# A change to a kernel

A Trainium2 kernel in raw Bass. Each change is traced through the code before it is run; then its result is given, and at the end why.

## The inputs

From the reference program:

~~~python
kernel_name = 'mk_seq_postln_d1_jaxref_r4_360aa1'
_drawn_inputs = setup_inputs
def setup_inputs(seed: int=0):
    np.random.seed(seed)
    _w = jnp.asarray
    def _L0_attn_setup():
        import math
        import jax, jax.numpy as jnp
        import numpy as np
        EPS_SUM = 1e-07
        EPS_NORM = 1e-12
        def _l2norm(x, axis):
            n = jnp.sqrt(jnp.sum(x * x, axis=axis, keepdims=True))
            return x / jnp.maximum(n, EPS_NORM)
        key = jax.random.key(seed)
        ks = jax.random.split(key, 5)
        b, N, C = (4, 1024, 256)
        x = jax.random.normal(ks[0], (b, N, C), dtype=jnp.float32)
        Wqkv = jax.random.normal(ks[1], (C, 3 * C), dtype=jnp.float32) / math.sqrt(C)
        bqkv = jax.random.normal(ks[2], (3 * C,), dtype=jnp.float32) * 0.01
        Wln = jax.random.normal(ks[3], (C, C), dtype=jnp.float32) / math.sqrt(C)
        bln = jax.random.normal(ks[4], (C,), dtype=jnp.float32) * 0.01
        return {'x': x, 'Wqkv': Wqkv, 'bqkv': bqkv, 'Wln': Wln, 'bln': bln}
    _L0_attn_in = _L0_attn_setup()
    def _L0_ffn_setup():
        import jax, jax.numpy as jnp
        import numpy as np
        B, S, D = (4, 1024, 256)
        E, H = (16, 128)
        key = jax.random.key(seed)
        k0, k1, k2, k3 = jax.random.split(key, 4)
        std = 1.0 / np.sqrt(D)
        input_tensor = jax.random.normal(k0, (B, S, D), dtype=jnp.float32)
        expert_sel = jax.random.normal(k1, (E, D), dtype=jnp.float32) * std
        keys = jax.random.normal(k2, (E, D, H), dtype=jnp.float32) * std
        values = jax.random.normal(k3, (E, H, D), dtype=jnp.float32) * (1.0 / np.sqrt(E * H))
        return {'input_tensor': input_tensor, 'expert_sel': expert_sel, 'keys': keys, 'values': values}
    _L0_ffn_in = _L0_ffn_setup()
    _d = {'L0_attn_x': _L0_attn_in['x'], 'L0_attn_Wqkv': _L0_attn_in['Wqkv'], 'L0_attn_bqkv': _L0_attn_in['bqkv'], 'L0_attn_Wln': _L0_attn_in['Wln'], 'L0_attn_bln': _L0_attn_in['bln'], 'L0_ffn_expert_sel': _L0_ffn_in['expert_sel'], 'L0_ffn_keys': _L0_ffn_in['keys'], 'L0_ffn_values': _L0_ffn_in['values']}
    _x0 = _d['L0_attn_x']
    _d['L0_attn_x'] = jax.random.normal(jax.random.fold_in(jax.random.key(seed), 1), (8, 1024, 256), dtype=_x0.dtype)
    del _x0
    return _d
def setup_inputs(seed=0):
    import zlib
    import numpy as np
    out = dict(_drawn_inputs(seed))
    spreads = {}
    factors = {'L0_attn_bln': 8.0}
    for name, (base, spread) in spreads.items():
        noise = np.random.default_rng([zlib.crc32(name.encode()), seed]).standard_normal(out[name].shape)
        drawn = base * np.exp(spread * noise) if base else spread * noise
        out[name] = jnp.asarray(drawn.astype(out[name].dtype))
    for name, factor in factors.items():
        out[name] = (out[name] * factor).astype(out[name].dtype)
    return out
~~~

## The kernel

This version passes the check below. Parts that the changes do not touch are left out, as marked.

~~~python
from contextlib import ExitStack
import concourse.bass as bass
from concourse import mybir
F32 = mybir.dt.float32
F32R = mybir.dt.float32r
ALU = mybir.AluOpType
ACT = mybir.ActivationFunctionType
AX_X = mybir.AxisListType.X
P = 128
B, N, C = 8, 1024, 256
E, H = 16, 128
M = C // P
T = N // P
GT = 4
GN = GT * P
G = T // GT
STEPS = G * E
LAG = 1
LOW = 32
EPS_SUM = 1e-7
EPS_NORM = 1e-12
EPS_LN = 1e-5
LIFT = 2.0 ** 20
WPIECES = 8
WPIECE = 2 * M * E * H // WPIECES
LOOP = dict(
    plan={
        0: [("QT", 2)], 1: [("ZA", 0), ("ZA", 1), ("QT", 3)], 2: [("ZN", 0), ("Y", 4)], 3: [("ZN", 1)], 4: [("Y", 5)],
        5: [("Y", 6), ("XT", 4)], 6: [("Y", 7), ("XT", 5)], 7: [("XT", 6), ("QK", 0)],
        8: [("XT", 7), ("QK", 1)], 9: [("GG", 0)], 10: [("QK", 2), ("GG", 1), ("LG", 1)], 11: [("QK", 3)],
        12: [("GG", 2), ("QK", 4)], 13: [("GG", 3)], 14: [("QK", 5)], 15: [("GG", 4), ("QK", 6)],
        16: [("GG", 5)], 17: [("ZA", 0), ("ZA", 1), ("QK", 7)], 18: [("GG", 6)], 19: [("KS", 0), ("ZN", 0), ("GG", 7)],
        20: [("ZN", 1)], 21: [("KV", 0), ("QT", 0)], 22: [("QT", 1)], 23: [("Y", 0)],
        24: [("Y", 1), ("XT", 0)], 25: [("Y", 2), ("XT", 1)], 26: [("Y", 3)], 27: [("XT", 2), ("XT", 3)],
        29: [("LG", 0)],
    },
    split_xT={4: 0, 9: 1}, split_x={5: 0, 10: 1, 13: 2, 16: 3},
# ... lines 38 to 40 left out
FIRST = dict(
# ... lines 42 to 52 left out
LAST = dict(plan={1: [("ZA", 0), ("ZA", 1), ("ZN", 0), ("ZN", 1)]}, split_xT={}, split_x={}, bias_x={}, scale_q={},
            gpsimd_xT=(), gpsimd_x=())
LAST_STEPS = 3
RING_KINDS = ("QT", "Y", "XT", "LG", "KS", "KV")
FIRST_STEP = min(FIRST["split_xT"])
SETUP_STEPS = (5, 8, 9, 10)
SIGMOID_STEP = 20
PIECE_STEPS = ((-1, 9), (-1, 17), (-1, 20), (0, 0), (0, 2), (0, 3), (0, 5), (0, 7))
PIECE_LO_STEPS = ((-1, 10), (-1, 18), (-1, 21), (0, 1), (0, 3), (0, 4), (0, 6), (0, 8))
PIECE_LOADS = ((-1, 11), (-1, 19), (-1, 24), (0, 1), (0, 3), (0, 4))
def batch_offset(kind, a):
    if kind in ("Y", "XT"):
        return int(a < GT)
    if kind == "QT":
        return int(a < T // 4)
    if kind == "LG":
        return 1 - a
    return 1
def schedule(it):
    if isinstance(it, int) and (it < 0 or it == B):
        return FIRST if it < 0 else LAST
    return LOOP
def stages(it, s):
    out = []
    for kind, a in schedule(it)["plan"].get(s, ()):
        if kind in ("ZA", "ZN"):
            g = 0 if s >= E else -1
            if 0 <= G * it + g < G * B:
                out.append((kind, a, g))
        elif 0 <= it + batch_offset(kind, a) < B:
            out.append((kind, a, batch_offset(kind, a)))
    return out
def ring_uses():
    return [(it, s, kind, a, off) for it in range(-1, B + 1) for s in range(STEPS)
            if not (it < 0 and s < FIRST_STEP) for kind, a, off in stages(it, s) if kind in RING_KINDS]
RING = ring_uses()
RING_AT = {u[:4]: n for n, u in enumerate(RING)}
def build_program(nc, x, xT, wqk, wvT, wln, b_qk, b_v, b_ln, esel, keys, values, ident_in, out):
    with ExitStack() as ctx:
        def sb(name, shape, dt=F32):
            return ctx.enter_context(nc.sbuf_tensor(name, shape, dt))
        def bank(name):
            return ctx.enter_context(nc.psum_tensor(name, [P, 512], F32))
        def sem(name):
            return ctx.enter_context(nc.semaphore(name))
# ... lines 98 to 106 left out
        ones = sb("ones", [P, P])
        eps_ln = sb("eps_ln", [P, 1])
        x_raw = sb("x_raw", [P, T, C])
        xT_raw = sb("xT_raw", [P, M, GN])
        xT_h, xT_l = sb("xT_h", [P, G, M, GN], F32R), sb("xT_l", [P, G, M, GN], F32R)
        x_h, x_l = sb("x_h", [P, 2, C], F32R), sb("x_l", [P, 2, C], F32R)
        qk = sb("qk", [P, 2 * C])
# ... lines 114 to 120 left out
        k2_total, k4_total = sb("k2_total", [P, C]), sb("k4_total", [P, C])
        col_sums = sb("col_sums", [P, 4, 2])
        col_norm, col_scale = sb("col_norm", [P, M, 2]), sb("col_scale", [P, M, 2])
        gT_h, gT_l = k2_h, k2_l
        kvw_h, kvw_l = sb("kvw_h", [P, M, C], F32R), sb("kvw_l", [P, M, C], F32R)
        qT_h, qT_l = sb("qT_h", [P, 2, 2, M, P], F32R), sb("qT_l", [P, 2, 2, M, P], F32R)
        y = sb("y", [P, 2, C])
        y_stats, y_mv = sb("y_stats", [P, 2, 6]), sb("y_mv", [P, 2, 2])
        y_std, y_rstd = sb("y_std", [P, 2]), sb("y_rstd", [P, 2])
        kvw = y
        x1 = sb("x1", [P, T, C])
        x1T_h, x1T_l = sb("x1T_h", [P, G, M, GN], F32R), sb("x1T_l", [P, G, M, GN], F32R)
        sel = sb("sel", [E, GN])
        sel_rows = sb("sel_rows", [P, E // 4, GN])
        sel_all = sb("sel_all", [P, 2, GN])
        gated = sb("gated", [P, GN])
        gated_h, gated_l = sb("gated_h", [P, 2, GN], F32R), sb("gated_l", [P, 2, GN], F32R)
        w_room = sb("w_room", [P, WPIECE])
        z = sb("z", [P, 2, 2, C])
        z_stats, z_mv = sb("z_stats", [P, 2, 2, 6]), sb("z_mv", [P, 2, 2, 2])
        z_std, z_rstd, z_shift = (sb(n, [P, 2, 2]) for n in ("z_std", "z_rstd", "z_shift"))
        w_stage = [w_room[:], z[:].rearrange("p a t c -> p (a t c)")]
        wqk_raw = x1[:, 0:4, :].rearrange("p (m a) c -> p m a c", m=M)
        wvT_raw, wln_raw = x1[:, 4:6, :], x1[:, 6:8, :]
        wqk_flat = wqk_raw.rearrange("p m a c -> p (m a) c")
        wqk_hi_flat = wqk_h[:].rearrange("p m (a c) -> p (m a) c", a=2)
        wqk_lo_flat = wqk_l[:].rearrange("p m (a c) -> p (m a) c", a=2)
        minus_mean, bias_mean = sb("minus_mean", [P, 2 * M]), sb("bias_mean", [P, 2])
        bqk_raw = sel_all[:, 0].rearrange("p (a c) -> p a c", a=2)
        bln_raw = y[:, 1]
        bv_col = sb("bv_col", [P, M])
        bv_wide = y[:, 0].rearrange("p (m n) -> p m n", m=M)
        table_ahead = sb("table_ahead", [P, 2])
        esel_raw = sb("esel_raw", [P, M, E])
        up_bank = [bank("up_bank0"), bank("up_bank1")]
        down_bank = [bank("down_bank0"), bank("down_bank1")]
        qk_bank, g_bank = bank("qk_bank"), bank("g_bank")
        ring_bank = [bank("ring_bank0"), bank("ring_bank1")]
        (w_qk_in, w_v_in, w_ln_in, bias_in, small_in) = map(sem, (
            "w_qk_in", "w_v_in", "w_ln_in", "bias_in", "small_in"))
        piece_in = [sem("piece_in0"), sem("piece_in1")]
        piece_hi, piece_lo = sem("piece_hi"), sem("piece_lo")
        (constants_set, wqk_summed, wqk_mean_set, wqk_hi, wqk_lo, bias_summed, bias_mean_set, qk_bias_set,
         bv_spread, wvl_made, wvl_hi, wvl_lo, esel_hi, esel_lo, bvl_made, bvl_copied, out_bias_set) = map(sem, (
             "constants_set", "wqk_summed", "wqk_mean_set", "wqk_hi", "wqk_lo", "bias_summed",
             "bias_mean_set", "qk_bias_set", "bv_spread", "wvl_made", "wvl_hi", "wvl_lo", "esel_hi",
             "esel_lo", "bvl_made", "bvl_copied", "out_bias_set"))
        x_in, xT_in = [sem("x_in0"), sem("x_in1")], sem("xT_in")
        xT_hi, xT_lo = sem("xT_hi"), sem("xT_lo")
        x_hi, x_lo, x_biased = map(sem, ("x_hi", "x_lo", "x_biased"))
        (qk_projected, qk_biased, q_squared, k_squared, q_fourth, k_eps, k_scaled, k_hi, k_fourth, k_lo,
         k_summed, k4_summed, g_added) = map(sem, (
             "qk_projected", "qk_biased", "q_squared", "k_squared", "q_fourth", "k_eps", "k_scaled",
             "k_hi", "k_fourth", "k_lo", "k_summed", "k4_summed", "g_added"))
        (q_lifted, q_rooted, q_floored, q_max, q_scale_set, g_hi, g_lo, cols_summed, cols_copied,
         cols_rooted, cols_inverted, kv_projected, cols_scaled) = map(sem, (
             "q_lifted", "q_rooted", "q_floored", "q_max", "q_scale_set", "g_hi", "g_lo", "cols_summed",
             "cols_copied", "cols_rooted", "cols_inverted", "kv_projected", "cols_scaled"))
        kv_summed, kv_hi, kv_lo = map(sem, ("kv_summed", "kv_hi", "kv_lo"))
        q_scaled = sem("q_scaled")
        q_transposed, qT_hi, qT_lo = map(sem, ("q_transposed", "qT_hi", "qT_lo"))
        (y_projected, y_added, y_stated, y_aggregated, y_rooted, y_inverted, x1_made, x1_transposed,
         x1T_hi, x1T_lo) = map(sem, (
             "y_projected", "y_added", "y_stated", "y_aggregated", "y_rooted", "y_inverted", "x1_made",
             "x1_transposed", "x1T_hi", "x1T_lo"))
        logits_made, logits_low, logits_summed, sel_made = map(sem, (
            "logits_made", "logits_low", "logits_summed", "sel_made"))
        rows_in = [sem("rows_in%d" % j) for j in range(4)]
        sel_spread, up_made, gate_applied, gated_hi, gated_lo, down_made = map(sem, (
            "sel_spread", "up_made", "gate_applied", "gated_hi", "gated_lo", "down_made"))
        last_out_made = sem("last_out_made")
        last_half_made = sem("last_half_made")
        (z_added, z_stated, z_aggregated, z_rooted, z_inverted, z_shift_made, out_made) = map(sem, (
            "z_added", "z_stated", "z_aggregated", "z_rooted", "z_inverted",
            "z_shift_made", "out_made"))
        stored = [sem("stored0"), sem("stored1")]
        stood = sem("stood")
        spread_ready = sem("spread_ready")
        def tile(b, t):
            return b * T + (t + 1)
        def pair(b, p):
            return b * (T // 2) + (p + 1)
        def half(b, h):
            return b * G + (h + 1)
        def out_pair(it, goff, p):
            return it * (2 * G) + (goff * 2 + p + 1)
        def at_least(eng, sm, count):
            if not isinstance(count, int) or count > 0:
                eng.wait_ge(sm, count)
        def stand_at(eng, sm, count):
            at_least(eng, sm, count)
            if not isinstance(count, int):
                eng.sem_inc(stood, 1)
        def ring_place(it, s, kind, a):
            rep = it if isinstance(it, int) else 1
            n = RING_AT[(rep, s, kind, a)]
            if n < 2:
                return ring_bank[n % 2], None, 0
            pit, ps, pkind, pa, poff = RING[n - 2]
            b = it + (pit - rep) + poff
            read = {"QT": lambda: (qT_lo, pair(b, pa)), "Y": lambda: (y_added, tile(b, pa)),
                    "XT": lambda: (x1T_lo, tile(b, pa)), "LG": lambda: (logits_summed, half(b, pa)),
                    "KS": lambda: (cols_copied, b + 1), "KV": lambda: (kv_summed, b * M + M)}[pkind]()
            return (ring_bank[n % 2],) + read
        def ring_of(it, s, kind, a):
            rep = it if isinstance(it, int) else 1
            return ring_bank[RING_AT[(rep, s, kind, a)] % 2]
        def planned(it, s, kinds):
            return [(k, a, off) for k, a, off in stages(it if isinstance(it, int) else 1, s) if k in kinds]
        def transposed_first(planned_stages):
            return sorted(planned_stages, key=lambda stage: stage[0] != "XT")
        def has(it, off, lo=0):
            return not isinstance(it, int) or lo <= it + off < B
        def run(eng, step):
            for s in range(FIRST_STEP, STEPS):
                step(-1, s)
            for s in range(STEPS):
                step(0, s)
            for it in range(1, B):
                for s in range(STEPS):
                    step(it, s)
            for s in range(LAST_STEPS):
                step(B, s)
        def it_is(it, s, first):
            return isinstance(it, int) and it < 0 and s == first
        def first_iteration(it):
            return isinstance(it, int) and it < 0
        def qk_bank_of(it, t):
            return up_bank[1] if first_iteration(it) and t % 2 else qk_bank
        def qk_of(it, t):
            return gated if first_iteration(it) and t % 2 else qk
        def x_h_of(it, i):
            return gated_h[:, :, 0:C] if first_iteration(it) and i % 2 else x_h[:]
        def x_l_of(it, i):
            return gated_l[:, :, 0:C] if first_iteration(it) and i % 2 else x_l[:]
        def last_iteration(it):
            return isinstance(it, int) and it == B
        def step_exists(it, s, lag=0):
            return not isinstance(it, int) or 0 <= it * STEPS + s - lag < B * STEPS
        def step_no(it, s, lag=0):
            return it * STEPS + (s - lag)
# ... lines 262 to 265 left out
        def piece(i, part):
            flat = (keys_flat, vals_flat)[i % 2]
            return flat[part][:, (i // 2) * WPIECE:(i // 2 + 1) * WPIECE]
        def first_group(it, g):
            return isinstance(it, int) and it == 0 and g == 0
        block = ctx.enter_context(nc.Block())
        @block.sync
        def _(sp):
            def load_half(it, h):
                at_least(sp, xT_lo, half(it + 1, h) - 1)
                sp.dma_start(xT_raw[:], xT[it + 1, :, h]).then_inc(xT_in, 16)
                at_least(sp, y_added, tile(it, GT * h + GT - 1))
                sp.dma_start(x_raw[:, GT * h:GT * h + GT],
                             x_dram[it + 1, :, GT * h:GT * h + GT]).then_inc(x_in[h], 16)
            def load_piece(i):
                src = (keys, values)[i % 2]
                sp.dma_start(w_stage[i % 2], src[:, (i // 2) * WPIECE:(i // 2 + 1) * WPIECE]
                             ).then_inc(piece_in[i % 2], 16)
            def store_pair(it, goff, p):
                if last_iteration(it):
                    sp.wait_ge(out_made, 2 * out_pair(it, goff, -1) + p + 1)
                    sp.wait_ge(last_out_made, p + 1)
                else:
                    at_least(sp, out_made, 2 * out_pair(it, goff, p))
                g = goff % G
                b = it + (goff - g) // G
                t = GT * g + 2 * p
                sp.dma_start(out_dram[b, :, t:t + 2], z[:, p]).then_inc(stored[p], 16)
            def move_rows(it, off, g):
                stand_at(sp, sel_made, half(it + off, g))
                at_least(sp, sel_spread, (it + off) * STEPS + g * E)
                for j in (1, 2, 3, 0):
                    sp.dma_start(sel_rows[0:P:32, j], sel[j:E:4, :]).then_inc(rows_in[j], 16)
            sp.dma_start(wqk_raw, wqk).then_inc(w_qk_in, 16)
            sp.dma_start(xT_raw[:], xT[0, :, 0]).then_inc(xT_in, 16)
            sp.dma_start(bqk_raw, b_qk.partition_broadcast(P)).then_inc(bias_in, 16)
            sp.dma_start(x_raw[:, 0:GT], x_dram[0, :, 0:GT]).then_inc(x_in[0], 16)
            sp.dma_start(wvT_raw, wvT).then_inc(w_v_in, 16)
            sp.dma_start(wln_raw, wln).then_inc(w_ln_in, 16)
            for dst, src in ((bln_raw, b_ln.partition_broadcast(P)), (bv_col[:], b_v), (esel_raw[:], esel),
                             (ident[:], ident_in)):
                sp.dma_start(dst, src).then_inc(small_in, 16)
            load_half(-1, 1)
            for i in range(2):
                load_piece(i)
            def step(it, s):
                if isinstance(it, int) and (it, s) in PIECE_LOADS:
                    i = 2 + PIECE_LOADS.index((it, s))
                    sp.wait_ge(piece_lo, i - 1)
                    load_piece(i)
                if s == 0 and has(it, 1):
                    load_half(it, 0)
                if s == 7 and has(it, 1) and not (isinstance(it, int) and it < 0):
                    load_half(it, 1)
                for kind, a, off in planned(it, s, ("LG", "ZN")):
                    if kind == "LG":
                        move_rows(it, off, a)
                    else:
                        store_pair(it, off, a)
            run(sp, step)
            for p in range(2):
                sp.wait_ge(stored[p], 16 * G * B)
        @block.gpsimd
        def _(pool):
            nc.gpsimd.memset(ones[:], 1.0).then_inc(constants_set, 1)
            nc.gpsimd.memset(eps_ln[:], EPS_LN).then_inc(constants_set, 1)
            nc.gpsimd.memset(esel_h[:].bitcast(F32), 0.0).then_inc(constants_set, 1)
            nc.gpsimd.memset(esel_hl[:].bitcast(F32), 0.0).then_inc(constants_set, 1)
            for s in range(FIRST_STEP, STEPS):
                if FIRST["split_x"].get(s - 1) in FIRST["gpsimd_x"]:
                    i = FIRST["split_x"][s - 1]
                    pool.wait_ge(x_hi, i + 1)
                    nc.gpsimd.tensor_tensor(x_l_of(-1, i), x_raw[:, 2 * i:2 * i + 2], x_h_of(-1, i).bitcast(F32),
                                            ALU.subtract).then_inc(x_lo, 1)
                if FIRST["split_xT"].get(s - 1) in FIRST["gpsimd_xT"]:
                    h = FIRST["split_xT"][s - 1]
                    pool.wait_ge(xT_hi, h + 1)
                    nc.gpsimd.tensor_tensor(xT_l[:, h], xT_raw[:], xT_h[:, h].bitcast(F32),
                                            ALU.subtract).then_inc(xT_lo, 1)
                for kind, t, off in planned(-1, s - 1, ("QK",)):
                    if t > 0:
                        pool.wait_ge(k_fourth, tile(0, t))
                        pool.wait_ge(k4_summed, tile(0, t - 1))
                        nc.gpsimd.tensor_tensor(k4_total[:], k4_total[:], k4[:], ALU.add).then_inc(k4_summed, 1)
            def spread_group(grp):
                for e in range(E):
                    stand_at(pool, gate_applied, grp * E + (e - 1))
                    i, j = divmod(e, 4)
                    if e == 0:
                        stand_at(pool, sel_made, grp + 1)
                        row = sel[0:1, :]
                    else:
                        if e <= 4:
                            stand_at(pool, rows_in[j], grp * 16 + 16)
                        row = sel_rows[32 * i:32 * i + 1, j]
                    nc.gpsimd.partition_broadcast(sel_all[:, e % 2], row, P).then_inc(sel_spread, 1)
            pool.wait_ge(qk_bias_set, 2)
            nc.gpsimd.partition_broadcast(sel_all[:, 1, 0:P], ones[0:1, :], P).then_inc(spread_ready, 1)
            pool.wait_ge(spread_ready, 1)
            spread_group(0)
            for grp in range(1, B * G):
                spread_group(grp)
        @block.scalar
        def _(act):
            def copy(dst, src, **kw):
                return nc.scalar.activation(dst, src, ACT.Copy, **kw)
            def wqk_split_hi():
                act.wait_ge(wqk_mean_set, 1)
                for i in range(2 * M):
                    nc.scalar.activation(wqk_hi_flat[:, i], wqk_flat[:, i], ACT.Identity,
                                         bias=minus_mean[:, i:i + 1]).then_inc(wqk_hi, 1)
            def wvl_esel_hi():
                act.wait_ge(wvl_made, 1)
                copy(wvl_h[:].rearrange("p m c -> p (m c)"), down_bank[0][:]).then_inc(wvl_hi, 1)
                act.wait_ge(constants_set, 4)
                act.wait_ge(small_in, 64)
                copy(esel_hl[:, :, 0:E], esel_raw[:])
                copy(esel_h[:, :, 0:E], esel_raw[:]).then_inc(esel_hi, 1)
            def weights_hi(i):
                act.wait_ge(piece_in[i % 2], 16 * (i // 2 + 1))
                copy(piece(i, 0), w_stage[i % 2]).then_inc(piece_hi, 1)
            def split_hi(it, s):
                sch = schedule(it)
                if s in sch["split_xT"] and has(it, 1):
                    h = sch["split_xT"][s]
                    at_least(act, xT_in, (it + 1) * (16 * G) + 16 * (h + 1))
                    at_least(act, y_projected, tile(it, GT * h + GT - 1))
                    copy(xT_h[:, h], xT_raw[:]).then_inc(xT_hi, 1)
                if s in sch["split_x"] and has(it, 1):
                    i = sch["split_x"][s]
                    at_least(act, x_in[i // 2], (it + 1) * 16 + 16)
                    at_least(act, g_added, tile(it + 1, 2 * i - (3 if first_iteration(it) else 1)))
                    copy(x_h_of(it, i), x_raw[:, 2 * i:2 * i + 2]).then_inc(x_hi, 1)
            def squares(it, b, t):
                n = tile(b, t)
# ... lines 401 to 412 left out
            def k_normalised_hi(b, t):
                n = tile(b, t)
                act.wait_ge(k_scaled, n)
                at_least(act, g_added, n - 2)
                at_least(act, kv_projected, b)
                copy(k2_h[:, t % 2], k2[:, t % 2], scale=k_scale[:, t % 2:t % 2 + 1]).then_inc(k_hi, 1)
                at_least(act, k4_summed, n - 1)
                nc.scalar.activation(k4[:], k2[:, t % 2], ACT.Square,
                                     scale=k_scale[:, t % 2:t % 2 + 1]).then_inc(k_fourth, 1)
            def early(it, s):
                for kind, t, off in planned(it, s - 1, ("QK", "KS", "LG")):
                    if kind == "LG":
                        act.wait_ge(logits_summed, half(it + off, t))
                        nc.scalar.activation(sel[:], sel[:], ACT.Sigmoid).then_inc(sel_made, 1)
                    elif kind == "QK":
                        k_normalised_hi(it + off, t)
                        if t == T - 1:
                            act.wait_ge(q_lifted, it + off + 1)
                            nc.scalar.activation(q_root[:], q4_lifted[:], ACT.Sqrt).then_inc(q_rooted, 1)
                    else:
                        act.wait_ge(cols_copied, it + off + 1)
                        nc.scalar.activation(col_norm[:], col_sums[:, 0:M], ACT.Sqrt).then_inc(cols_rooted, 1)
            def late(it, s):
                for kind, a, off in planned(it, s - 1, ("ZN",)):
                    n = out_pair(it, off, a)
                    act.wait_ge(z_shift_made, n)
                    for i in range(2 if not last_iteration(it) else 1):
                        nc.scalar.activation(z[:, a, i], z[:, a, i], ACT.Identity, bias=z_shift[:, a, i:i + 1],
                                             scale=z_rstd[:, a, i:i + 1]).then_inc(out_made, 1)
                for kind, a, off in transposed_first(
                        planned(it, s, ("QK", "GG", "KV", "QT", "Y", "XT", "LG", "ZN"))):
                    b = it + off
                    if kind == "QK":
                        squares(it, b, a)
                    elif kind == "GG" and a == T - 1:
                        act.wait_ge(g_added, tile(b, a))
                        copy(gT_h[:].rearrange("p m c -> p (m c)"), g_bank[:]).then_inc(g_hi, 1)
                    elif kind == "KV":
                        for m in range(M):
                            act.wait_ge(kv_summed, b * M + m + 1)
                            act.wait_ge(cols_scaled, b + 1)
                            at_least(act, y_projected, b * T)
                            copy(kvw_h[:, m], kvw[:, m], scale=col_scale[:, m, 0:1]).then_inc(kv_hi, 1)
                    elif kind == "QT":
                        act.wait_ge(q_transposed, pair(b, a))
                        at_least(act, y_projected, tile(b, 2 * a - 3))
                        copy(qT_h[:, a % 2].rearrange("p t m n -> p (t m n)"),
                             ring_of(it, s, kind, a)[:]).then_inc(qT_hi, 1)
                    elif kind == "Y":
                        act.wait_ge(y_aggregated, tile(b, a))
                        nc.scalar.activation(y_std[:, a % 2:a % 2 + 1], y_mv[:, a % 2, 1:2], ACT.Sqrt,
                                             bias=eps_ln[:]).then_inc(y_rooted, 1)
                    elif kind == "XT":
                        g, i = divmod(a, GT)
                        act.wait_ge(x1_transposed, tile(b, a))
                        at_least(act, up_made, (b - 1) * STEPS + (g + 1) * E)
                        copy(x1T_h[:, g, :, i * P:(i + 1) * P],
                             ring_of(it, s, kind, a)[:, 0:C].rearrange("p (m n) -> p m n", m=M)
                             ).then_inc(x1T_hi, 1)
                    elif kind == "LG":
                        act.wait_ge(logits_made, half(b, a))
                        for j in range(4):
                            at_least(act, rows_in[j], b * (16 * G) + 16 * a)
                        at_least(act, sel_spread, b * STEPS + a * E - (E - 1))
                        copy(sel[:], ring_of(it, s, kind, a)[LOW:LOW + E, :]).then_inc(logits_low, 1)
                    elif kind == "ZN":
                        n = out_pair(it, off, a)
                        act.wait_ge(z_aggregated, 2 * n)
                        nc.scalar.activation(z_std[:, a], z_mv[:, a, :, 1], ACT.Sqrt,
                                             bias=eps_ln[:]).then_inc(z_rooted, 1)
            def step(it, s):
                early(it, s)
                if step_exists(it, s):
                    f = step_no(it, s)
                    act.wait_ge(gate_applied, f + 1)
                    at_least(act, down_made, f - 1)
                    copy(gated_h[:, s % 2], gated[:]).then_inc(gated_hi, 1)
                late(it, s)
                if it_is(it, s, 4):
                    wqk_split_hi()
                split_hi(it, s)
                if it_is(it, s, SIGMOID_STEP):
                    nc.scalar.activation(table_ahead[:, 1:2], eps_ln[:], ACT.Sigmoid)
                if it_is(it, s, SETUP_STEPS[2]):
                    wvl_esel_hi()
                if isinstance(it, int) and (it, s) in PIECE_STEPS:
                    weights_hi(PIECE_STEPS.index((it, s)))
            act.wait_ge(constants_set, 4)
# ... lines 501 to 503 left out
        def _(dve):
            V = nc.vector
            def wqk_split_lo():
                dve.wait_ge(w_qk_in, 16)
                V.tensor_reduce(minus_mean[:], wqk_flat, AX_X, ALU.add).then_inc(wqk_summed, 1)
                dve.wait_ge(wqk_summed, 1)
                V.tensor_scalar(minus_mean[:], minus_mean[:], -1.0 / C, None, ALU.mult).then_inc(wqk_mean_set, 1)
                dve.wait_ge(wqk_mean_set, 1)
                for i in range(2 * M):
                    dve.wait_ge(wqk_hi, i + 1)
                    V.scalar_tensor_tensor(out=wqk_lo_flat[:, i], in0=wqk_flat[:, i], scalar=minus_mean[:, i:i + 1],
                                           in1=wqk_hi_flat[:, i].bitcast(F32), op0=ALU.add,
                                           op1=ALU.subtract).then_inc(wqk_lo, 1)
            def centre_qk_bias():
                dve.wait_ge(bias_in, 16)
                V.tensor_reduce(bias_mean[:], bqk_raw, AX_X, ALU.add).then_inc(bias_summed, 1)
                dve.wait_ge(bias_summed, 1)
                V.tensor_scalar(bias_mean[:], bias_mean[:], 1.0 / C, None, ALU.mult).then_inc(bias_mean_set, 1)
                dve.wait_ge(bias_mean_set, 1)
                for a in range(2):
                    V.tensor_scalar(qk_bias[:, a * C:(a + 1) * C], bqk_raw[:, a], bias_mean[:, a:a + 1],
                                    None, ALU.subtract).then_inc(qk_bias_set, 1)
            def spread_bv():
                dve.wait_ge(qk_bias_set, 2)
                dve.wait_ge(small_in, 64)
                dve.wait_ge(constants_set, 4)
                for m in range(M):
                    V.tensor_scalar(bv_wide[:, m], ones[:], bv_col[:, m:m + 1], None,
                                    ALU.mult).then_inc(bv_spread, 1)
# ... lines 533 to 545 left out
            def split_lo(it, s):
                sch = schedule(it)
                if s - 1 in sch["split_xT"] and has(it, 1) and sch["split_xT"][s - 1] not in sch["gpsimd_xT"]:
                    h = sch["split_xT"][s - 1]
                    dve.wait_ge(xT_hi, half(it + 1, h))
                    V.tensor_tensor(xT_l[:, h], xT_raw[:], xT_h[:, h].bitcast(F32),
                                    ALU.subtract).then_inc(xT_lo, 1)
# ... lines 553 to 563 left out
            def add_qk_bias(it, s):
                for kind, t, off in planned(it, s, ("QK",)):
                    dve.wait_ge(qk_projected, tile(it + off, t))
                    at_least(dve, q_fourth, tile(it + off, t) - (2 if first_iteration(it) else 1))
                    V.tensor_tensor(qk_of(it, t)[:], qk_bank_of(it, t)[:], qk_bias[:], ALU.add).then_inc(qk_biased, 1)
            def layer_norm(dst, src, mv, rstd):
                return V.tensor_scalar(dst, src, mv[:, 0:1], rstd, ALU.subtract, ALU.mult)
# ... lines 571 to 584 left out
            def finish_ys(it, s):
                ys = planned(it, s, ("Y",))
                for _, a, off in ys:
                    dve.wait_ge(y_rooted, tile(it + off, a))
                    V.reciprocal(y_rstd[:, a % 2:a % 2 + 1], y_std[:, a % 2:a % 2 + 1]).then_inc(y_inverted, 1)
                for _, a, off in ys:
                    dve.wait_ge(y_inverted, tile(it + off, a))
                    at_least(dve, x1_transposed, tile(it + off - 1, a))
                    layer_norm(x1[:, a], y[:, a % 2], y_mv[:, a % 2],
                               y_rstd[:, a % 2:a % 2 + 1]).then_inc(x1_made, 1)
            def early(it, s):
                for kind, a, off in transposed_first(
# ... lines 597 to 601 left out
                    if kind == "QK":
# ... lines 603 to 608 left out
                        if a == T - 1:
                            dve.wait_ge(q_fourth, tile(b, a))
                            V.tensor_scalar(q4_lifted[:], q4_sum[:], LIFT * LIFT, 1e-30, ALU.mult,
                                            ALU.max).then_inc(q_lifted, 1)
                            V.tensor_scalar(q_floor[:], q_sum[:], EPS_SUM, EPS_NORM * LIFT, ALU.add,
                                            ALU.mult).then_inc(q_floored, 1)
# ... lines 615 to 655 left out
            def add_zs(it, s):
                for kind, a, off in planned(it, s, ("ZA",)):
# ... lines 658 to 661 left out
                    else:
                        dve.wait_ge(down_made, it * STEPS + (off + 1) * E)
                    at_least(dve, stored[a], it * (16 * G) + off * 16)
                    if isinstance(it, int) and it == 0:
# ... lines 666 to 669 left out
            def late(it, s):
                if not first_iteration(it):
                    add_qk_bias(it, s)
                for kind, a, off in planned(it, s - 1, ("QK",)):
# ... lines 674 to 695 left out
                    if a == T - 1:
                        b = it + off
                        dve.wait_ge(q_rooted, b + 1)
                        dve.wait_ge(q_floored, b + 1)
                        V.tensor_tensor(q_root[:], q_root[:], q_floor[:], ALU.max).then_inc(q_max, 1)
                        dve.wait_ge(q_max, b + 1)
                        V.reciprocal(q_scale[:], q_root[:]).then_inc(q_scale_set, 1)
                for kind, a, off in planned(it, s, ("KS", "KV", "Y", "LG", "ZN")):
                    b = it + off
                    if kind == "Y":
                        if (kind, a, off) == planned(it, s, ("Y",))[0]:
                            add_ys(it, s)
                    if kind == "KS":
                        dve.wait_ge(cols_summed, b + 1)
                        sums = ring_of(it, s, kind, a)
                        V.tensor_scalar(col_sums[:, 0:M].rearrange("p a b -> p (a b)"), sums[:, 0:2 * M],
                                        EPS_NORM ** 2, None, ALU.max)
                        V.tensor_copy(col_sums[:, M:2 * M].rearrange("p a b -> p (a b)"),
                                      sums[:, 2 * M:4 * M]).then_inc(cols_copied, 1)
                    elif kind == "KV":
                        dve.wait_ge(kv_projected, b + 1)
                        dve.wait_ge(cols_copied, b + 1)
                        for m in range(M):
                            V.scalar_tensor_tensor(out=kvw[:, m], in0=bvl[:], scalar=col_sums[:, M + m, 0:1],
                                                   in1=ring_of(it, s, kind, a)[:, m * C:(m + 1) * C],
                                                   op0=ALU.mult, op1=ALU.add).then_inc(kv_summed, 1)
                    elif kind == "LG":
                        dve.wait_ge(logits_low, half(b, a))
                        V.tensor_tensor(sel[:], ring_of(it, s, kind, a)[0:E, :], sel[:],
                                        ALU.add).then_inc(logits_summed, 1)
                    elif kind == "ZN":
                        n = out_pair(it, off, a)
                        dve.wait_ge(z_added, n)
                        for i in range(2):
                            V.bn_stats(z_stats[:, a, i], z[:, a, i]).then_inc(z_stated, 1)
                        for i in range(2):
                            stand_at(dve, z_stated, 2 * n - 1 + i)
                            V.bn_aggr(z_mv[:, a, i], z_stats[:, a, i]).then_inc(z_aggregated, 1)
                if s in schedule(it)["scale_q"] and has(it, 1):
                    for t in schedule(it)["scale_q"][s]:
                        dve.wait_ge(q_scale_set, it + 2)
                        V.tensor_scalar(q2[:, t], q2[:, t], q_scale[:, t:t + 1], LIFT, ALU.mult,
                                        ALU.mult).then_inc(q_scaled, 1)
            def weights_lo(i):
                dve.wait_ge(piece_hi, i + 1)
                V.tensor_tensor(piece(i, 1), w_stage[i % 2], piece(i, 0).bitcast(F32),
                                ALU.subtract).then_inc(piece_lo, 1)
            def step(it, s):
# ... lines 744 to 747 left out
                    wqk_split_lo()
                split_lo(it, s)
                if it_is(it, s, 5):
                    centre_qk_bias()
                if it_is(it, s, SETUP_STEPS[0]):
                    spread_bv()
                if it_is(it, s, SETUP_STEPS[3]):
                    wvl_esel_lo()
                add_zs(it, s)
                if step_exists(it, s):
                    f = step_no(it, s)
                    dve.wait_ge(up_made, f + 1)
                    dve.wait_ge(sel_spread, f + 1)
                    at_least(dve, gated_lo, f)
                    V.scalar_tensor_tensor(out=gated[:], in0=up_bank[s % 2][:], scalar=0.0,
                                           in1=sel_all[:, s % 2], op0=ALU.max,
                                           op1=ALU.mult).then_inc(gate_applied, 1)
                late(it, s)
                if step_exists(it, s):
                    dve.wait_ge(gated_hi, f + 1)
                    V.tensor_tensor(gated_l[:, s % 2], gated[:],
                                    gated_h[:, s % 2].bitcast(F32), ALU.subtract).then_inc(gated_lo, 1)
                if isinstance(it, int) and (it, s) in PIECE_LO_STEPS:
                    weights_lo(PIECE_LO_STEPS.index((it, s)))
            run(dve, step)
        @block.tensor
        def _(pe):
            mm = nc.tensor.matmul
            def product(dst, pairs, start, stop=True, **kw):
                n = 3 * len(pairs)
                i = 0
                for (lh, ll), (rh, rl) in pairs:
                    for lhs, rhs in ((lh, rh), (lh, rl), (ll, rh)):
                        last = mm(dst, lhs, rhs, start=start and i == 0, stop=stop and i == n - 1, **kw)
                        i += 1
                return last
            def both(hi, lo, *index):
                return hi[index], lo[index]
# ... lines 786 to 799 left out
            ALL = slice(None)
            def layer1(it, s):
                for kind, a, off in planned(it, s, ("QK", "GG", "KS", "KV", "QT", "Y", "XT", "LG")):
# ... lines 803 to 807 left out
                    if kind == "QK":
                        h, i = divmod(a, GT)
                        pe.wait_ge(xT_lo, half(b, h))
                        at_least(pe, qk_biased, tile(b, a) - (2 if first_iteration(it) else 1))
                        product(qk_bank_of(it, a)[:], [(both(xT_h, xT_l, ALL, h, m, slice(i * P, (i + 1) * P)),
# ... lines 813 to 878 left out
            def step(it, s):
                if step_exists(it, s):
# ... lines 881 to 887 left out
                    product(up_bank[s % 2][:], [(both(keys_h, keys_l, ALL, e, m, ALL),
                                                 both(x1T_h, x1T_l, ALL, g, m, ALL)) for m in range(M)],
                            start=True).then_inc(up_made, 1)
                layer1(it, s)
                if it_is(it, s, SETUP_STEPS[1]):
                    make_wvl()
                if step_exists(it, s, LAG):
                    e = (s - LAG) % E
                    f = step_no(it, s, LAG)
                    grp = 2 * it + (s - LAG) // E
                    pe.wait_ge(gated_lo, f + 1)
                    if first_group(it, (s - LAG) // E) and e % (E // 4) == 0:
                        pe.wait_ge(piece_lo, 2 * (e // 4) + 2)
                    r = (s - LAG) % 2
                    for t in range(GT):
# ... lines 903 to 907 left out
                        last = product(down_bank[a][:, i * C:(i + 1) * C],
# ... lines 909 to 911 left out
                                       skip_group_check=True)
                    last.then_inc(down_made, 1)
            run(pe, step)
def kernel(**inputs):
# ... lines 916 to 918 left out
    def given(name):
        return np.asarray(inputs["L0_" + name])
    def chunked(w):
        return w.reshape(-1, P, w.shape[-1]).transpose(1, 0, 2)
# ... lines 923 to 941 left out
    aps = [nc.dram_tensor("in_" + name, a.shape, mybir.dt.from_np(a.dtype), kind="ExternalInput").ap()
           for name, a in arrays.items()]
    out = nc.dram_tensor("out", (B, N, C), F32, kind="ExternalOutput").ap()
# ... lines 945 to 948 left out
~~~

## The check

Each version is built for the chip and then run in the instruction-level simulator with its race detector on. The run must end, and the outputs must be finite and agree with the reference within bounds. A version can fail by a data race, a semaphore race, a deadlock, NaN or inf, wrong values, a read of memory that it has not written, or a refusal by the build. The simulator fills memory that was never written with NaN and refuses most reads of bytes that still belong to an earlier tile.

## Change 1, to the kernel above

~~~diff
--- before.py
+++ after.py
@@ -16,6 +16,8 @@
 G = T // GT
 STEPS = G * E
 LAG = 1
+SPREAD = 4
+AHEAD = 3
 LOW = 32
 EPS_SUM = 1e-7
 EPS_NORM = 1e-12
@@ -130,9 +132,9 @@
         kvw = y
         x1 = sb("x1", [P, T, C])
         x1T_h, x1T_l = sb("x1T_h", [P, G, M, GN], F32R), sb("x1T_l", [P, G, M, GN], F32R)
-        sel = sb("sel", [E, GN])
-        sel_rows = sb("sel_rows", [P, E // 4, GN])
-        sel_all = sb("sel_all", [P, 2, GN])
+        sel = sb("sel", [E, G, GN])
+        sel_all = sb("sel_all", [P, SPREAD, GN])
+        sel_out = nc.dram_tensor("sel_out", (G, E, GN), F32, kind="Internal").ap()
         gated = sb("gated", [P, GN])
         gated_h, gated_l = sb("gated_h", [P, 2, GN], F32R), sb("gated_l", [P, 2, GN], F32R)
         w_room = sb("w_room", [P, WPIECE])
@@ -146,7 +148,7 @@
         wqk_hi_flat = wqk_h[:].rearrange("p m (a c) -> p (m a) c", a=2)
         wqk_lo_flat = wqk_l[:].rearrange("p m (a c) -> p (m a) c", a=2)
         minus_mean, bias_mean = sb("minus_mean", [P, 2 * M]), sb("bias_mean", [P, 2])
-        bqk_raw = sel_all[:, 0].rearrange("p (a c) -> p a c", a=2)
+        bqk_raw = sel_all[:, SPREAD - 1].rearrange("p (a c) -> p a c", a=2)
         bln_raw = y[:, 1]
         bv_col = sb("bv_col", [P, M])
         bv_wide = y[:, 0].rearrange("p (m n) -> p m n", m=M)
@@ -185,9 +187,10 @@
              "x1_transposed", "x1T_hi", "x1T_lo"))
         logits_made, logits_low, logits_summed, sel_made = map(sem, (
             "logits_made", "logits_low", "logits_summed", "sel_made"))
-        rows_in = [sem("rows_in%d" % j) for j in range(4)]
-        sel_spread, up_made, gate_applied, gated_hi, gated_lo, down_made = map(sem, (
-            "sel_spread", "up_made", "gate_applied", "gated_hi", "gated_lo", "down_made"))
+        sel_written = sem("sel_written")
+        spread_in = [sem("spread_in%d" % j) for j in range(SPREAD)]
+        up_made, gate_applied, gated_hi, gated_lo, down_made = map(sem, (
+            "up_made", "gate_applied", "gated_hi", "gated_lo", "down_made"))
         last_out_made = sem("last_out_made")
         last_half_made = sem("last_half_made")
         (z_added, z_stated, z_aggregated, z_rooted, z_inverted, z_shift_made, out_made) = map(sem, (
@@ -195,7 +198,6 @@
             "z_shift_made", "out_made"))
         stored = [sem("stored0"), sem("stored1")]
         stood = sem("stood")
-        spread_ready = sem("spread_ready")
         def tile(b, t):
             return b * T + (t + 1)
         def pair(b, p):
@@ -291,11 +293,17 @@
                 b = it + (goff - g) // G
                 t = GT * g + 2 * p
                 sp.dma_start(out_dram[b, :, t:t + 2], z[:, p]).then_inc(stored[p], 16)
-            def move_rows(it, off, g):
-                stand_at(sp, sel_made, half(it + off, g))
-                at_least(sp, sel_spread, (it + off) * STEPS + g * E)
-                for j in (1, 2, 3, 0):
-                    sp.dma_start(sel_rows[0:P:32, j], sel[j:E:4, :]).then_inc(rows_in[j], 16)
+            def write_sel(it, off, g):
+                sp.wait_ge(sel_made, half(it + off, g))
+                sp.dma_start(sel_out[g], sel[:, g]).then_inc(sel_written, 16)
+            def spread(it, s):
+                f = it * STEPS + s + AHEAD
+                grp, e = divmod(f, E)
+                if e == 0:
+                    sp.wait_ge(sel_written, (grp + 1) * 16)
+                at_least(sp, gate_applied, f - SPREAD + 1)
+                sp.dma_start(sel_all[:, f % SPREAD],
+                             sel_out[grp % G, e].partition_broadcast(P)).then_inc(spread_in[f % SPREAD], 16)
             sp.dma_start(wqk_raw, wqk).then_inc(w_qk_in, 16)
             sp.dma_start(xT_raw[:], xT[0, :, 0]).then_inc(xT_in, 16)
             sp.dma_start(bqk_raw, b_qk.partition_broadcast(P)).then_inc(bias_in, 16)
@@ -315,13 +323,14 @@
                     load_piece(i)
                 if s == 0 and has(it, 1):
                     load_half(it, 0)
-                if s == 7 and has(it, 1) and not (isinstance(it, int) and it < 0):
+                if s == 8 and has(it, 1) and it >= 0:
                     load_half(it, 1)
-                for kind, a, off in planned(it, s, ("LG", "ZN")):
-                    if kind == "LG":
-                        move_rows(it, off, a)
-                    else:
-                        store_pair(it, off, a)
+                for kind, a, off in planned(it, s - 1, ("LG",)):
+                    write_sel(it, off, a)
+                for kind, a, off in planned(it, s if last_iteration(it) else s - 2, ("ZN",)):
+                    store_pair(it, off, a)
+                if 0 <= it * STEPS + s + AHEAD < B * STEPS:
+                    spread(it, s)
             run(sp, step)
             for p in range(2):
                 sp.wait_ge(stored[p], 16 * G * B)
@@ -347,24 +356,6 @@
                         pool.wait_ge(k_fourth, tile(0, t))
                         pool.wait_ge(k4_summed, tile(0, t - 1))
                         nc.gpsimd.tensor_tensor(k4_total[:], k4_total[:], k4[:], ALU.add).then_inc(k4_summed, 1)
-            def spread_group(grp):
-                for e in range(E):
-                    stand_at(pool, gate_applied, grp * E + (e - 1))
-                    i, j = divmod(e, 4)
-                    if e == 0:
-                        stand_at(pool, sel_made, grp + 1)
-                        row = sel[0:1, :]
-                    else:
-                        if e <= 4:
-                            stand_at(pool, rows_in[j], grp * 16 + 16)
-                        row = sel_rows[32 * i:32 * i + 1, j]
-                    nc.gpsimd.partition_broadcast(sel_all[:, e % 2], row, P).then_inc(sel_spread, 1)
-            pool.wait_ge(qk_bias_set, 2)
-            nc.gpsimd.partition_broadcast(sel_all[:, 1, 0:P], ones[0:1, :], P).then_inc(spread_ready, 1)
-            pool.wait_ge(spread_ready, 1)
-            spread_group(0)
-            for grp in range(1, B * G):
-                spread_group(grp)
         @block.scalar
         def _(act):
             def copy(dst, src, **kw):
@@ -423,7 +414,7 @@
                 for kind, t, off in planned(it, s - 1, ("QK", "KS", "LG")):
                     if kind == "LG":
                         act.wait_ge(logits_summed, half(it + off, t))
-                        nc.scalar.activation(sel[:], sel[:], ACT.Sigmoid).then_inc(sel_made, 1)
+                        nc.scalar.activation(sel[:, t], sel[:, t], ACT.Sigmoid).then_inc(sel_made, 1)
                     elif kind == "QK":
                         k_normalised_hi(it + off, t)
                         if t == T - 1:
@@ -471,10 +462,8 @@
                              ).then_inc(x1T_hi, 1)
                     elif kind == "LG":
                         act.wait_ge(logits_made, half(b, a))
-                        for j in range(4):
-                            at_least(act, rows_in[j], b * (16 * G) + 16 * a)
-                        at_least(act, sel_spread, b * STEPS + a * E - (E - 1))
-                        copy(sel[:], ring_of(it, s, kind, a)[LOW:LOW + E, :]).then_inc(logits_low, 1)
+                        at_least(act, sel_written, b * (16 * G) + 16 * (a - 1))
+                        copy(sel[:, a], ring_of(it, s, kind, a)[LOW:LOW + E, :]).then_inc(logits_low, 1)
                     elif kind == "ZN":
                         n = out_pair(it, off, a)
                         act.wait_ge(z_aggregated, 2 * n)
@@ -721,7 +710,7 @@
                                                    op0=ALU.mult, op1=ALU.add).then_inc(kv_summed, 1)
                     elif kind == "LG":
                         dve.wait_ge(logits_low, half(b, a))
-                        V.tensor_tensor(sel[:], ring_of(it, s, kind, a)[0:E, :], sel[:],
+                        V.tensor_tensor(sel[:, a], ring_of(it, s, kind, a)[0:E, :], sel[:, a],
                                         ALU.add).then_inc(logits_summed, 1)
                     elif kind == "ZN":
                         n = out_pair(it, off, a)
@@ -757,10 +746,10 @@
                 if step_exists(it, s):
                     f = step_no(it, s)
                     dve.wait_ge(up_made, f + 1)
-                    dve.wait_ge(sel_spread, f + 1)
+                    dve.wait_ge(spread_in[f % SPREAD], 16 * (f // SPREAD + 1))
                     at_least(dve, gated_lo, f)
                     V.scalar_tensor_tensor(out=gated[:], in0=up_bank[s % 2][:], scalar=0.0,
-                                           in1=sel_all[:, s % 2], op0=ALU.max,
+                                           in1=sel_all[:, s % SPREAD], op0=ALU.max,
                                            op1=ALU.mult).then_inc(gate_applied, 1)
                 late(it, s)
                 if step_exists(it, s):
~~~

### Trace

1. The hunks, in order.
   - Constants `SPREAD = 4` and `AHEAD = 3` are added.
   - `sel` becomes [16, 2, 512]. `sel_rows` goes. `sel_all` grows from 2 to 4 slots. `sel_out`, a DRAM tensor (2, 16, 512), is new.
   - `bqk_raw` moves from slot 0 to slot 3 of `sel_all`.
   - Semaphores `rows_in`, `sel_spread` and `spread_ready` go. `sel_written` and `spread_in[0..3]` arrive.
   - On the sync queue, `move_rows` becomes `write_sel` (SBUF to DRAM) plus `spread` (DRAM to all partitions).
   - `load_half(it, 1)` moves from s == 7 to s == 8. `write_sel` is taken from the plan of s - 1. `store_pair` is taken from the plan of s - 2, except in the last iteration. `spread` runs on every step.
   - gpsimd loses `spread_group` and the warm-up broadcast.
   - ScalarE and VectorE index `sel[:, t]` or `sel[:, a]`. The low copy waits on `sel_written`. The gate waits on `spread_in[f % SPREAD]` and reads `sel_all[:, s % SPREAD]`.

2. Space per partition: `sel` goes from 2 to 4 KiB, `sel_rows` frees 8 KiB, and `sel_all` goes from 4 to 8 KiB. The net is 2 KiB less, so nothing grows.

3. Operands. `sel_out[g]` is [16, 512] and so is `sel[:, g]`. `sel_out[grp % G, e].partition_broadcast(P)` gives 128 x 512 fp32 for `sel_all[:, f % SPREAD]`, which is [128, 512]. A broadcast source may repeat according to the Trainium skill's DMA page, and the destination names each element once. The dtypes are equal, so no cast is needed on the sync queue. These are legal.

4. Is `bqk_raw` in slot 3 overwritten before `centre_qk_bias` reads it? The first `spread` to slot 3 is f = 3, at (0, 0). Its gate count is 3 - 4 + 1 = 0, so `at_least` adds no wait. However, f = 0 came earlier on the same sync queue and waited for `sel_written` >= 16. That needs `sel_made`, which needs `logits_summed`, which VectorE issues after `centre_qk_bias` at s = 5. VectorE itself waited on `qk_bias_set` in `spread_bv`. The bias read is therefore finished first. The removed gpsimd wait on `qk_bias_set` protected only the old broadcast, which is gone too.

5. Slot reuse in `sel_all`: f = 4 goes to slot 0 and waits for `gate_applied` >= 1, which is the gate of f = 0. For f = 20 the wait is 17, the gate of f = 16, again slot 0. The gate at f waits for `spread_in[f % 4]` >= 16 * (f // 4 + 1). For f = 20 that is 96, the sixth DMA on that semaphore. The next DMA on a given `spread_in` is issued only after the gate that waited for the previous one, so only one is in flight per semaphore. Because 32 is divisible by 4, `s % SPREAD` equals `f % SPREAD`. The ring is sound.

6. Reuse of `sel[:, a]`: the low copy for (b, a) waits for `sel_written` >= 32b + 16(a - 1). For b = 1, a = 0 that is 16, meaning group 0 has been written out of `sel[:, 0]`. For b = 1, a = 1 it is 32, meaning group 1. The counts match the slots. Two `write_sel` DMAs could share the semaphore in flight, but `spread` with e == 0 waits for the full count of each group between them.

7. Is `sel_out[g]` read after it has been written? `spread` at e == 0 waits for `sel_written` >= (grp + 1) * 16 on the queue that issues the reads. That wait must have its increment issued earlier on the same queue, because `write_sel` is issued by `sp` too and is the only incrementer. The question is whether the step order provides that.

8. Second half of a batch, `LG` 1. LOOP has 10: `("LG", 1)` with offset 0, so `write_sel(it, 0, 1)` comes at s = 11. The matching `spread` has f = 32it + 16, so s = 13. For it = 0 this waits for `sel_written` >= 32, two steps after the write was issued. This order is right.

9. First half of the next batch, `LG` 0. LOOP has 29: `("LG", 0)`, with offset 1 - 0 = 1. The diff does not touch that plan. `for kind, a, off in planned(it, s - 1, ("LG",))` finds it when s - 1 = 29, so `write_sel(it, 1, 0)` is issued at s = 30.
   The matching `spread` is f = 32it + s + 3 = 32(it + 1), giving s = 29. With it = 0: f = 32, `divmod(32, 16)` = (2, 0), and the wait is `sp.wait_ge(sel_written, 48)`.

10. Count of `sel_written` at (0, 29) on the sync queue. Group 0 was written in iteration -1, or else the wait at f = 0 would already have blocked. Group 1 was written at (0, 11). The total is 32. At s = 29, `planned(0, 28, ("LG",))` is empty because the plan has no key 28, so no third write has been issued. The third, `write_sel(0, 1, 0)`, is at s = 30, behind the wait in the program order of `sp`. The wait needs 48 and the semaphore can only reach 32.

11. Can another engine supply the missing 16? `sel_written` is incremented only in `write_sel`, and only `step` on `sp` calls it. ScalarE merely waits on it. The sync queue stops at (0, 29). VectorE later stops at (1, 0), where it waits for `spread_in[0]` >= 16 * 9 with only f = 0, 4, ..., 28 spread, a count of 128. TensorE and ScalarE then stop behind it.

12. Iteration -1. Its plan is in left-out lines, so the step of its `LG` 0 cannot be read. The `spread` of f = 0 falls at s = 29 there. If that plan held `LG` 0 at 29 as well, the same stop would come at (-1, 29). The finding does not depend on it, since (0, 29) uses LOOP.

13. Remaining places. `store_pair` moves to s = 4, 5, 21 and 22, after its `ZN` steps 2, 3, 19 and 20. It waits on `out_made`, which ScalarE raises one step after `ZN`. For it = 8 it stays at s = 1. `load_half(it, 1)` at s = 8 still precedes `split_xT` at 9. `sel_out[g]` is rewritten only after a `sel_made` that follows the gates of the group it held. None of these adds an earlier failure.

14. Weighing. Slots, shapes and counts are sound, and no race is found on the printed lines. The self-wait of the sync queue at (0, 29) is certain on every schedule: the wait for 48 stands ahead of the only instruction that could bring the count there. The forecast is a deadlock.

Verdict before the run: it deadlocks (chance of passing: 2 in 100).

### Result

The version deadlocked.

~~~text
DeadlockException: Deadlock detected!
simulate(): machine quiescent with 5 timeline(s) still parked — deadlock:
  Core 0: SP waits for an instruction of its own.
  Core 0: SP is stuck at I-158 (EventSemaphore, just before kernel.py:305): sel_written (Sem181) is 32 and must be >= 48. SP I-161 (DMACopy, kernel.py:298) would add 16, but comes 2 instructions after this wait, on the same engine; 13 more instructions would add to it.
  Core 0: DVE is stuck at I-4140 (EventSemaphore, just before kernel.py:751): spread_in0 (Sem182) is 128 and must be >= 144. SP I-159 (DMACopy, kernel.py:305) would add 16, but comes 1 instruction after I-158, where SP is stuck; 55 more instructions would add to it.
  Core 0: PL is stuck at I-15742 (EventSemaphore, just after kernel.py:358): barrier_Pool_Activation_PE_DVE_SP_gather (Sem96) is 0 and must be >= 4. ACT I-15733 (Drain, just after kernel.py:431) would add 1, but comes 1261 instructions after I-1259, where ACT is stuck; 3 more instructions would add to it.
  Core 0: ACT is stuck at I-1259 (EventSemaphore, just before kernel.py:362): gate_applied (Sem187) is 32 and must be >= 33. DVE I-4141 (TensorScalarPtr, kernel.py:751) would add 1, but comes 1 instruction after I-4140, where DVE is stuck; 223 more instructions would add to it.
  Core 0: PE is stuck at I-9112 (EventSemaphore, just before kernel.py:770): gated_lo (Sem189) is 32 and must be >= 33. DVE I-4143 (TensorTensor, kernel.py:757) would add 1, but comes 2 instructions after I-4140, where DVE is stuck; 223 more instructions would add to it.
~~~

## Trying a fix

Steps 9 and 10 found it: SP I-158 is the `sp.wait_ge(sel_written, 48)` at (0, 29), the value stands at 32, and I-161, the write from `write_sel(0, 1, 0)`, follows on SP at s = 30. `AHEAD = 3` sets that order; the repair must put write before wait.

~~~diff
--- before.py
+++ after.py
@@ -18,5 +18,5 @@
 LAG = 1
 SPREAD = 4
-AHEAD = 3
+AHEAD = 2
 LOW = 32
 EPS_SUM = 1e-7
~~~

With `AHEAD = 2` the group's first `spread` falls at s = 30, after `write_sel` in the same step, and at s = 14 for the other half. The gate at step n still finds its row issued at n - 2, and the piece loads at (0, 3) and (0, 4) wait only on gates already supplied. Slot counts follow f and stay right. The first write came early enough, since the run reached 32. A race beyond step 29 that the deadlock hid is the remaining risk. Chance of passing: 88 in 100.

The patched version passed the check.

The run confirms that the patched version passes; it was not run on a chip. Putting the write ahead of the wait cures the fault at the cost of one step of prefetch. Issuing `write_sel` from `planned(it, s, ("LG",))` with `AHEAD = 3` would, by the printed order, also do; this is untested. The forecast's piece loads wait on no gate directly: the line is `sp.wait_ge(piece_lo, i - 1)`.

## Why change 1 failed

A queue cannot pass a wait whose missing increment comes from a later instruction on that same queue. The rule comes from the message and the code. A chip would hang too, since the Trainium skill's page on hangs names unsatisfiable semaphore waits as a cause. Before the change, SP issued the row moves but never waited for them: the waits on `rows_in` stood on gpsimd and ScalarE.

The trace in hindsight. The trace's forecast was right, and by the true cause. Steps 9 and 10 decided it, and step 11's figures for VectorE hold as well.

Step 1 is false in "`spread` runs on every step": the guard `0 <= it * STEPS + s + AHEAD < B * STEPS` admits it from (-1, 29) to (7, 28), and in the patched version from (-1, 30) to (7, 29).

Step 12 left open whether iteration -1 stops first, because the `FIRST` plan is left out. The failing run settles it, since that iteration was passed. Step 4 also leans on that unseen plan in placing `logits_summed` after `centre_qk_bias`; the patched version's pass is in keeping with that order.

To carry over. When a prefetch distance is added to a queue that also issues the producing DMA, compute the step of the wait and the step of the producer for each producer in the schedule, including the one that crosses an iteration's end. The producer must come first in that queue's program order.
